# A change to a kernel

A Trainium2 kernel in raw Bass. Each change is traced through the code before it is run; then its result is given, and at the end why.

## The inputs

From the reference program:

~~~python
kernel_name = 'mk_adaln_d1_jaxref_r8_cbb38b'
_drawn_inputs = setup_inputs
def setup_inputs(seed: int=0):
    np.random.seed(seed)
    _w = jnp.asarray
    def _L0_attn_setup():
        import jax, jax.numpy as jnp
        import numpy as np
        import math
        D = 128
        H = 16
        HEAD_D = D // H
        T = 256
        B = 4
        key = jax.random.key(seed)
        k1, k2, k3 = jax.random.split(key, 3)
        x = jax.random.normal(k1, (B, T, D), dtype=jnp.float32)
        w_attn = jax.random.normal(k2, (D, D + 2 * HEAD_D), dtype=jnp.float32) * (1.0 / math.sqrt(D))
        w_proj = jax.random.normal(k3, (D, D), dtype=jnp.float32) * (1.0 / math.sqrt(D))
        return {'x': x, 'w_attn': w_attn, 'w_proj': w_proj}
    _L0_attn_in = _L0_attn_setup()
    def _L0_ffn_setup():
        import jax, jax.numpy as jnp
        import numpy as np
        B, S, D, H, E, K = (2, 128, 128, 64, 16, 4)
        HS = 2 * H
        def silu(z):
            return z * jax.nn.sigmoid(z)
        key = jax.random.key(seed)
        ks = jax.random.split(key, 8)
        sc = lambda fan_in: 1.0 / np.sqrt(fan_in)
        x = jax.random.normal(ks[0], (B, S, D), jnp.float32)
        gate_w = jax.random.normal(ks[1], (E, D), jnp.float32) * sc(D)
        ws_in = jax.random.normal(ks[2], (D, HS), jnp.float32) * sc(D)
        vs_in = jax.random.normal(ks[3], (D, HS), jnp.float32) * sc(D)
        ws_out = jax.random.normal(ks[4], (HS, D), jnp.float32) * sc(HS)
        e_win = jax.random.normal(ks[5], (E, D, H), jnp.float32) * sc(D)
        e_vin = jax.random.normal(ks[6], (E, D, H), jnp.float32) * sc(D)
        e_wout = jax.random.normal(ks[7], (E, H, D), jnp.float32) * sc(H)
        return {'x': x, 'gate_w': gate_w, 'ws_in': ws_in, 'vs_in': vs_in, 'ws_out': ws_out, 'e_win': e_win, 'e_vin': e_vin, 'e_wout': e_wout}
    _L0_ffn_in = _L0_ffn_setup()
    _L0_c = _w((lambda *s: np.random.randn(*s).astype(np.float32) * 0.05)(2, 128))
    _L0_wmod = _w((lambda *s: np.random.randn(*s).astype(np.float32) * 0.05)(128, 6 * 128) * 128 ** (-0.5))
    _d = {'L0_attn_x': _L0_attn_in['x'], 'L0_attn_w_attn': _L0_attn_in['w_attn'], 'L0_attn_w_proj': _L0_attn_in['w_proj'], 'L0_ffn_gate_w': _L0_ffn_in['gate_w'], 'L0_ffn_ws_in': _L0_ffn_in['ws_in'], 'L0_ffn_vs_in': _L0_ffn_in['vs_in'], 'L0_ffn_ws_out': _L0_ffn_in['ws_out'], 'L0_ffn_e_win': _L0_ffn_in['e_win'], 'L0_ffn_e_vin': _L0_ffn_in['e_vin'], 'L0_ffn_e_wout': _L0_ffn_in['e_wout'], 'L0_c': _L0_c, 'L0_wmod': _L0_wmod}
    _x0 = _d['L0_attn_x']
    _d['L0_attn_x'] = jax.random.normal(jax.random.fold_in(jax.random.key(seed), 1), (2, 1024, 128), dtype=_x0.dtype)
    del _x0
    return _d
def setup_inputs(seed=0):
    import zlib
    import numpy as np
    out = dict(_drawn_inputs(seed))
    spreads = {}
    factors = {}
    for name, (base, spread) in spreads.items():
        noise = np.random.default_rng([zlib.crc32(name.encode()), seed]).standard_normal(out[name].shape)
        drawn = base * np.exp(spread * noise) if base else spread * noise
        out[name] = jnp.asarray(drawn.astype(out[name].dtype))
    for name, factor in factors.items():
        out[name] = (out[name] * factor).astype(out[name].dtype)
    return out
~~~

## The kernel

This version passes the check below. Parts that the changes do not touch are left out, as marked.

~~~python
import concourse.bass as bass
from concourse import mybir
from contextlib import ExitStack
def adaln_attention_moe_kernel(nc, x_d, w_attn_d, w_proj_d, gate_d, ws_in_d, vs_in_d, ws_out_d,
                               e_win_d, e_vin_d, e_wout_d, c_d, wmod_d, out_d):
    f32, bf16, f32r = mybir.dt.float32, mybir.dt.bfloat16, mybir.dt.float32r
    ALU, ACT, AX = mybir.AluOpType, mybir.ActivationFunctionType, mybir.AxisListType
    B, T, D = x_d.shape
    P = 128
    HD = (w_attn_d.shape[1] - D) // 2
    H = D // HD
    E, _, F = e_win_d.shape
    TOPK = 4
    TB = T // P
    NU = B * TB
    CH = 4 * P
    NC = B * T // CH
    CB = T // CH
    G = 4
    HG = H // G
    GORDER = (0, 2, 1, 3)
    SCALE = float(HD) ** -0.5
    EPS = 1e-5
    LOW = -3.0e38
    NS, NM, NPB = 3, 3, 3
    FC = E * F // P
    EC = P // F
    Q = 64
    HH = H // 2
    NPAIR = HH // 2
    PRODUCTS = ((0, 2), (0, 1), (1, 1), (0, 0), (1, 0), (2, 0))
    KROWS = len(PRODUCTS) * HD
    MROWS, SROWS = 2 * KROWS, 2 * KROWS + 4
    LO_ROWS, MID_ROWS = HD, 3 * HD
    CHUNKS = [c for half in range(CB) for c in range(half, NC, CB)]
    LAST = CHUNKS[-1]
    order = [u for c in CHUNKS for u in (range(4 * c + 3, 4 * c - 1, -1) if c == LAST else range(4 * c, 4 * c + 4))]
    place = {u: p for p, u in enumerate(order)}
    turn_of = {c: i for i, c in enumerate(CHUNKS)}
    jobs = []
# ... lines 41 to 51 left out
    blocks = [(u, kt, i == 0, i == u % TB) for u in order for i, kt in enumerate([u % TB, *range(u % TB)])]
    first_block = {u: next(n for n, x in enumerate(blocks) if x[0] == u) for u in order}
    last_block = {u: first_block[u] + u % TB for u in order}
    STEP = 0.87
    MAX_LEAD, MAX_RATE = 9.0, 0.74
    SPACE = {"shift": 1.3, "oT": 1.7, "yT": 1.2, "proj": 1.4, "h2": 1.6, "route": 1.3, "combT": 1.3, "turn": 1.5, "gates": 1.3,
             "hT": 1.6, "q0": 2.6, "q1": 2.6, "k": 2.6, "v": 1.2, "gated": 0.0}
    RANK = ("shift", "gates", "proj", "yT", "oT", "hT", "q0", "q1", "k", "v", "h2", "route", "combT", "turn", "down")
    plan = []
    side, smalls, vins = [], [], []
    st = dict(now=0.0, job=0, spent=0.0, free=0.0, ffn=0, up=0, h_ready={}, down=None)
    def then(x):
        kind, a = x[0], (*x, None)[1]
        now = st["now"]
        if kind == "split_max":
            smalls.append((now + 1.6, ("shift", a)))
        elif kind == "oT":
            smalls.append((now + 1.9, ("yT", a)))
        elif kind == "yT":
            smalls.append((now + 1.3, ("proj", a)))
        elif kind == "proj":
            if place[a] % 4 == 3:
                side.append((now + 0.5, ("norm2", a // 4)))
        elif kind == "norm2":
            smalls.append((now + 4.0, ("h2", a)))
        elif kind == "h2":
            side.append((now + 1.6, ("h2_split", a)))
            smalls.append((now + 1.6, ("route", a)))
            st["h_ready"][turn_of[a]] = now + 5.0
        elif kind == "route":
            side.append((now + 1.4, ("pick", a)))
        elif kind == "pick":
            smalls.append((now + 3.2, ("combT", a)))
        elif kind == "combT":
            side.append((now + 3.6, ("spread", a)))
        elif kind == "norm":
            smalls.append((now + 4.0, ("hT", a)))
        elif kind == "hT":
            smalls.append((now + 1.6, ("q0", a)))
        elif kind in ("q0", "q1"):
            side.append((now + 1.6, ("q_rest", a, int(kind[1]))))
            smalls.append((now + 2.6, ("q1" if kind == "q0" else "k", a)))
        elif kind == "k":
            side.append((now + 1.6, ("k_rest", a)))
            side.append((now + 2.6, ("k_mid", a)))
            side.append((now + 5.2, ("k_set", a)))
            smalls.append((now + 2.6, ("v", a)))
        elif kind == "spread":
            for f in range(1, FC + 1):
                side.append((now + 14.0 + 1.9 * f, ("gate", a, f)))
        elif kind == "gate":
            vins.append((now + 1.7, ("vin", a, x[2])))
        elif kind == "vin" and x[2] == FC:
            smalls.append((now + 1.0, ("down", a)))
        elif kind == "gated":
            smalls.append((now + 1.0, ("turn", a)))
    def emit(x):
        plan.append(x)
        then(x)
    def maxes():
        while vins and vins[0][0] <= st["now"]:
            emit(vins.pop(0)[1])
        while st["job"] < len(jobs) and st["spent"] <= st["now"] * MAX_RATE + MAX_LEAD:
            one_max()
    def one_max():
        j = st["job"]
        st["job"] += 1
        st["spent"] += 0.07 + 0.565 * jobs[j][5] * jobs[j][7] / CH
        plan.append(("max", j))
        if j == last_job[jobs[j][0]]:
            emit(("split_max", jobs[j][0]))
    def others():
        for x in sorted(side):
            if x[0] <= st["now"]:
                side.remove(x)
                emit(x[1])
        if st["down"]:
            c, f = st["down"]
            plan.append(("down", c, f))
            st["down"] = (c, f + 1)
            if f == FC:
                st["down"] = None
                st["free"] = st["now"] + 1.0
                side.append((st["now"] + 0.9, ("gated", c)))
                st["ffn"] += 1
            return
        ripe = sorted((x for x in smalls if x[0] <= st["now"]), key=lambda x: (RANK.index(x[1][0]), x[0]))
        if ripe and st["now"] >= st["free"]:
            x = ripe[0]
            smalls.remove(x)
            if x[1][0] == "down":
                st["down"] = (x[1][1], 0)
                return others()
            emit(x[1])
            st["free"] = st["now"] + SPACE[x[1][0]]
    def step(cost):
        st["now"] += cost
        maxes()
        others()
    c0, c1 = CHUNKS[0], CHUNKS[1]
    plan += [("stats", c0), ("silu",), ("norm", c0), ("cond",), ("stats", c1), ("norm", c1)]
    plan += [("hT", c0), ("q0", c0), ("q_rest", c0, 0), ("q1", c0), ("q_rest", c0, 1), ("k", c0), ("k_rest", c0), ("k_mid", c0), ("v", c0), ("k_set", c0)]
    plan += [("place", j) for j in range(2 * NPAIR)]
    side += [(3.0, ("k_set", c1)), (4.0, ("stats", CHUNKS[2])), (6.0, ("stats", CHUNKS[3]))]
    smalls += [(5.0, ("gates",))]
    side += [(8.0, ("norm", CHUNKS[2])), (90.0, ("norm", CHUNKS[3])), (2.0, ("fetch",)), (20.0, ("w_split", 0)),
             (24.0, ("w_split", 1)), (27.0, ("w_split", 2)), (10.0, ("picker",))]
    def through_shift(u):
        while st["job"] <= last_job[u]:
            one_max()
        while ("shift", u) not in plan:
            x = next(x for x in smalls if x[1] == ("shift", u))
            smalls.remove(x)
            emit(x[1])
    def max_of(u):
        while st["job"] <= last_job[u]:
            one_max()
# ... lines 169 to 177 left out
    for n, (u, kt, first, last) in enumerate(blocks):
# ... lines 179 to 185 left out
                if f == 0:
                    vins.append((st["now"] + 2.0, ("vin", CHUNKS[k], 0)))
            st["up"] += 1
        for g in GORDER:
            plan.append(("scores", n, g))
            step(STEP)
        if n:
            plan.append(("pv", n - 1))
            if blocks[n - 1][3]:
                plan.append(("evac", blocks[n - 1][0]))
                smalls.append((st["now"] + 2.0, ("oT", blocks[n - 1][0])))
    plan += [("pv", len(blocks) - 1), ("evac", order[-1])]
    k = st["up"]
    while side or smalls or vins or st["down"]:
# ... lines 200 to 228 left out
    q_no = {x[1]: n for n, x in enumerate(x for x in plan if x[0] == "q0")}
# ... lines 230 to 233 left out
    with ctx:
        def sb(name, shape, dt):
            return ctx.enter_context(nc.sbuf_tensor(name, shape, dt))
        def sem(name):
            return ctx.enter_context(nc.semaphore(name))
        xs = sb("xs", [P, NU, D], f32)
        xn = sb("xn", [P, 2, 4, D], f32)
        hT = sb("hT", [P, NC, CH], f32)
# ... lines 242 to 256 left out
        rowno, colno = sb("rowno", [P, 1], f32), sb("colno", [P, Q, 2], f32)
        has_mid, has_lo, is_one = sb("has_mid", [P, 1], f32), sb("has_lo", [P, 1], f32), sb("is_one", [P, 1], f32)
        k_hi_part = sb("k_hi_part", [P, CH], bf16)
        k_rest = sb("k_rest", [P, CH], f32)
# ... lines 261 to 271 left out
        qp = [sb(f"qp{i}", [Q, 2, CH, 2], bf16) for i in range(3)]
        placer = sb("placer", [Q, 3, NPAIR, MROWS], bf16)
        q_left = sb("q_left", [Q, CH, 2], f32)
        qa = sb("qa", [P, B, NPAIR, 2 * T], bf16)
        k_all = sb("k_all", [P, CH], bf16)
        ka = sb("ka", [P, 2, B, T], bf16)
        in_group = sb("in_group", [P, 4], f32)
        va = sb("va", [P, NU, 32], f32)
        mn = sb("mn", [P, 2, 2, 2, 2, NPAIR], f32)
        shift = sb("shift", [P, 2, 4, 2, NPAIR], bf16)
        shiftT = sb("shiftT", [32, 2, P], bf16)
        pr = sb("pr", [P, NPB, G, CH], f32)
        osb = sb("osb", [P, 2, CH], f32)
# ... lines 285 to 287 left out
        ident = sb("ident", [P, P], f32)
        identb = sb("identb", [P, P], bf16)
        onehot = sb("onehot", [P, Q, 2], bf16)
        tri = sb("tri", [P, Q], bf16)
        SENT = E + TOPK
# ... lines 293 to 297 left out
        comb_d = nc.dram_tensor("comb_rows", [NC, E, CH], f32, kind="Internal").ap()
        bank = [ctx.enter_context(nc.psum_tensor(f"bank{i}", [P, CH], f32)) for i in range(8)]
        s_bank, m_bank, o_bank = bank[0:NS], bank[NS:NS + NM], bank[6]
# ... lines 301 to 304 left out
        q_in = [sem(f"q_in{c}") for c in range(NC)]
        shift_in = [sem(f"shift_in{u}") for u in range(NU)]
        consts, wk_ready, rows_ready, cleared = sem("consts"), sem("wk_ready"), sem("rows_ready"), sem("cleared")
        placer_ready = sem("placer_ready")
        tri_ready, picker_ready = sem("tri_ready"), sem("picker_ready")
        dve, pool = sem("dve"), sem("pool")
        stats_ready, rstd_ready, xn_ready = sem("stats_ready"), sem("rstd_ready"), sem("xn_ready")
# ... lines 312 to 314 left out
        q_hi, k_hi, q_parts, k_mid, k_left, k_done = (
            sem("q_hi"), sem("k_hi"), sem("q_parts"), sem("k_mid"), sem("k_left"),
            sem("k_done"))
        s_ready, s_read, m_ready, m_read = sem("s_ready"), sem("s_read"), sem("m_ready"), sem("m_read")
        max_split, masked = sem("max_split"), sem("masked")
# ... lines 320 to 326 left out
        def placed(j):
            half, r = divmod(j, NPAIR)
            q0 = 2 * (c0 % CB * CH) + half * CH
            return qa[0:MROWS, c0 // CB, r, q0:q0 + CH]
        block = ctx.enter_context(nc.Block())
        @block.sync
        def _(sp):
            xv = x_d.rearrange("b (t p) d -> p (b t) d", p=P)
            sp.dma_start(xs[:, 4 * c0:4 * c0 + 4, :], xv[:, 4 * c0:4 * c0 + 4, :]).then_inc(x_in[c0], 16)
            sp.dma_start(w_attn[:, :], w_attn_d).then_inc(w_attn_in, 16)
            for c in CHUNKS[1:]:
                sp.dma_start(xs[:, 4 * c:4 * c + 4, :], xv[:, 4 * c:4 * c + 4, :]).then_inc(x_in[c], 16)
            sp.dma_start(gate_w[:, :], gate_d).then_inc(gate_in, 16)
            sp.dma_start(w_proj[:, :], w_proj_d).then_inc(w_proj_in, 16)
            for x in plan:
                kind = x[0]
                if kind == "q_rest" and x[2] and x[1] != c0:
                    c = x[1]
                    b, t0 = c // CB, c % CB * CH
                    sp.wait_ge(q_hi, 2 * q_no[c] + 2)
                    for i in range(3):
                        if i == 1:
                            sp.wait_ge(q_parts, q_no[c] + 1)
                        for n in range(len(PRODUCTS)):
                            if PRODUCTS[n][0] == i:
                                for hf in range(2):
                                    r = KROWS * hf + n * HD
                                    sp.dma_start(qa[r:r + HD, b, :, 2 * t0:2 * t0 + 2 * CH],
                                                 qp[i][32 * hf:32 * hf + 32, q_no[c] % 2, :, :]).then_inc(q_in[c], 16)
                elif kind == "fetch":
                    for i, w_d in enumerate((e_win_d, e_vin_d)):
                        sp.dma_start(sl[:, 2 * i:2 * i + 2, :].rearrange("p s (e f) -> p (s e) f", f=F),
                                     w_d.rearrange("e d f -> d e f")).then_inc(w_in, 16)
                    sp.dma_start(w_out[:, 1:, :], e_wout_d.rearrange("(c s) f d -> (s f) c d", s=EC)).then_inc(w_in, 16)
                    sp.dma_start(sl[:, 4, 0:P], ws_in_d).then_inc(w_in, 16)
                    sp.dma_start(sl[:, 4, P:2 * P], vs_in_d).then_inc(w_in, 16)
                    sp.dma_start(w_out[:, 0, :], ws_out_d).then_inc(w_in, 16)
                elif kind == "shift":
                    u = x[1]
                    b, t = u // TB, u % TB
                    sp.wait_ge(small_read[at[x]], use[x] + 1)
                    for hf in range(2):
                        for a in range(2):
                            r, s = MROWS + 2 * hf, 8 * (2 * hf + a)
                            q0 = 2 * (t * P + Q * a)
                            sp.dma_start(qa[r:r + 2, b, :, q0:q0 + 2 * Q],
                                         shiftT[s:s + 8, place[u] % 2, :]).then_inc(shift_in[u], 16)
                elif kind == "combT" and x[1] != LAST:
                    c = x[1]
                    sp.wait_ge(small_read[at[x]], use[x] + 1)
                    sp.dma_start(comb_d[c], combT[:, turn_of[c] % 2, :]).then_inc(comb_out[c], 16)
                elif kind == "spread":
                    c = x[1]
                    sp.wait_ge(comb_out[c], 16)
                    if turn_of[c]:
                        sp.wait_ge(gated_up, FC * turn_of[c])
                    rows = comb_d[c].rearrange("(f s) t -> s f t", s=EC)
                    for s in range(EC):
                        sp.dma_start(comb_wide[F * s:F * s + F, :, :],
                                     rows[s].unsqueeze(0).broadcast_to([F, FC, CH])).then_inc(comb_in[c], 16)
                elif kind == "turn":
                    c = x[1]
                    ov = out_d.rearrange("b (t p) d -> p (b t) d", p=P)
                    sp.wait_ge(small_read[at[x]], use[x] + 1)
                    sp.dma_start(ov[:, 4 * c:4 * c + 4, :], xs[:, 4 * c:4 * c + 4, :]).then_inc(out_sent[c], 16)
            for c in range(NC):
                sp.wait_ge(out_sent[c], 16)
        @block.gpsimd
        def _(gp):
            steps = [0]
            def own(ins):
                steps[0] += 1
                ins.then_inc(pool, 1)
                gp.wait_ge(pool, steps[0])
            def split(hi, lo, whole, done):
                own(gp.tensor_copy(hi, whole))
                gp.tensor_tensor(lo, whole, hi, ALU.subtract).then_inc(done, 1)
# ... lines 404 to 411 left out
            for x in plan:
                kind = x[0]
                if kind in ("norm", "norm2"):
# ... lines 415 to 433 left out
                    if x == ("norm", c0):
                        gp.iota(colno[:, :, :], pattern=[[1, Q], [0, 2]], base=0, channel_multiplier=0,
                                allow_small_or_imprecise_dtypes=True).then_inc(rows_ready, 1)
                        own(gp.memset(va[:, :, :], 0.0))
                        gp.memset(va[:, :, HD:HD + 1], 1.0).then_inc(cleared, 1)
                        gp.wait_ge(consts, 1)
                        gp.tensor_copy(identb[:, :], ident[:, :]).then_inc(consts, 1)
                        own(gp.tensor_scalar(in_group[:, 2:3], rowno[:, :], float(MROWS), None, ALU.is_ge))
                        own(gp.tensor_scalar(in_group[:, 3:4], rowno[:, :], float(MROWS + 2), None, ALU.is_lt))
                        own(gp.tensor_tensor(in_group[:, 2:3], in_group[:, 2:3], in_group[:, 3:4], ALU.mult))
                        own(gp.tensor_scalar(in_group[:, 3:4], rowno[:, :], float(KROWS), None, ALU.is_lt))
                        own(gp.tensor_tensor(in_group[:, 0:1], in_group[:, 2:3], in_group[:, 3:4], ALU.add))
                        gp.tensor_scalar(in_group[:, 1:2], in_group[:, 0:1], -1.0, 1.0, ALU.mult, ALU.add
                                         ).then_inc(rows_ready, 1)
                        gp.wait_ge(rows_ready, 3)
                        own(gp.memset(placer[:, :, :, :], 0.0))
                        for n, (i, j) in enumerate(PRODUCTS):
                            for r in range(NPAIR):
                                rows = placer[:, i, r, :].rearrange("p (f n d) -> p f n d", f=2, d=HD)[:, :, n, :]
                                ins = gp.affine_select(out=rows, in_=rows, compare_op=ALU.not_equal, fill=1.0, base=-r,
                                                       pattern=[[-HD * NPAIR, 2], [-NPAIR, HD]], channel_multiplier=1)
                        ins.then_inc(placer_ready, 1)
                        gp.wait_ge(placer_ready, 1)
                elif kind == "cond":
# ... lines 458 to 462 left out
                    own(gp.tensor_scalar(gs[:, 0, :], gs[:, 0, :], 0.25, None, ALU.max))
                    gp.tensor_tensor(gs[:, 0, :], gs[:, 0, :], gs[:, 1, :], ALU.mult).then_inc(gs_ready, 1)
                elif kind == "gates":
                    gp.wait_ge(small_read[at[x]], use[x] + 1)
# ... lines 467 to 472 left out
                    gp.tensor_tensor(w_projg[:, :, :], gw[:, 0, :, :], w_proj[:, :].unsqueeze(1).broadcast_to([P, B, D]),
                                     ALU.mult).then_inc(projg_ready, 1)
                elif kind == "q_rest" and x[1] != c0 and x[2]:
                    c = x[1]
                    k = q_no[c]
                    gp.wait_ge(small_read[at["q0", c]], use["q0", c] + 1)
                    gp.wait_ge(small_read[at["q1", c]], use["q1", c] + 1)
                    own(gp.tensor_copy(qp[1][:, k % 2, :, :], q_left[:, :, :]))
                    gp.tensor_tensor(qp[2][:, k % 2, :, :], q_left[:, :, :], qp[1][:, k % 2, :, :], ALU.subtract
# ... lines 482 to 527 left out
        def _(act):
            act.dma_start(cT[:, :], c_d.rearrange("b d -> d b"), allow_slow_non_contiguous=True).then_inc(c_in, 16)
            act.dma_start(wmod[:, :, :], wmod_d.rearrange("k (j d) -> k j d", j=6)).then_inc(wmod_in, 16)
            for x in plan:
# ... lines 532 to 535 left out
                elif kind in ("hT", "h2"):
# ... lines 537 to 539 left out
                    if kind == "hT":
                        act.wait_ge(small_read[at["cond",]], use["cond",] + 1)
                    else:
                        act.wait_ge(gs_ready, 1)
# ... lines 544 to 546 left out
                elif kind in ("q0", "q1"):
# ... lines 548 to 550 left out
                    if k == 2:
                        act.wait_ge(m_read, in_m["place", 2 * NPAIR - 1] + 1)
                    elif k > 2:
                        act.wait_ge(q_in[CHUNKS[k - 2]], 12 * 16)
                    act.activation(qp[0][:, k % 2, :, int(kind[1])], small[at[x]][0:Q, :], ACT.Copy).then_inc(q_hi, 1)
                elif kind == "place" and x[1] % 2 == 0:
                    k = in_s[x]
                    act.wait_ge(s_ready, k + 1)
                    act.activation(placed(x[1]), s_bank[k % NS][0:MROWS, :], ACT.Copy).then_inc(s_read, 1)
                elif kind == "k":
                    c = x[1]
                    k = q_no[c]
                    act.wait_ge(small_ready[at[x]], use[x] + 1)
                    act.wait_ge(rows_ready, 4)
                    if k:
                        act.wait_ge(small_read[at["k", CHUNKS[k - 1]]], use["k", CHUNKS[k - 1]] + 1)
                    act.activation(k_hi_part[:, :], small[at[x]][:, :], ACT.Copy, scale=has_mid[:, :]).then_inc(k_hi, 1)
                elif kind == "k_mid":
                    c = x[1]
                    k = q_no[c]
                    act.wait_ge(small_read[at["k", c]], use["k", c] + 1)
                    if k:
                        act.wait_ge(k_left, k)
                    act.activation(k_mid_part[:, :], k_rest[:, :], ACT.Copy, scale=has_lo[:, :]).then_inc(k_mid, 1)
                elif kind == "shift":
                    u = x[1]
                    act.wait_ge(small_ready[at[x]], use[x] + 1)
                    if place[u] >= 2:
                        act.wait_ge(shift_in[order[place[u] - 2]], 64)
                    act.activation(shiftT[:, place[u] % 2, :], small[at[x]][0:32, 0:P // 2].bitcast(bf16),
                                   ACT.Copy).then_inc(small_read[at[x]], 1)
                elif kind == "scores":
# ... lines 583 to 625 left out
        def _(v):
            steps = [0]
            def own(ins):
                steps[0] += 1
                ins.then_inc(dve, 1)
                v.wait_ge(dve, steps[0])
            for x in plan:
# ... lines 633 to 661 left out
                elif kind == "cond":
# ... lines 663 to 674 left out
                    own(v.tensor_copy(mod[:, :, :], small[at[x]][:, 0:6 * B].rearrange("p (j b) -> p j b", b=B)))
                    v.tensor_scalar(mod[:, 1, :], mod[:, 1, :], 1.0, None, ALU.add).then_inc(small_read[at[x]], 1)
                    v.wait_ge(rows_ready, 2)
                    v.tensor_scalar(onehot[:, :, :], colno[:, :, :], rowno[:, 0:1], None, ALU.is_equal)
                    v.tensor_scalar(tri[:, :], colno[:, :, 0], rowno[:, 0:1], LOW, ALU.is_gt, ALU.mult).then_inc(tri_ready, 1)
                    v.wait_ge(rows_ready, 3)
                    v.wait_ge(tri_ready, 1)
                    own(v.tensor_scalar(has_mid[:, :], rowno[:, :], float(KROWS), -float(KROWS), ALU.is_ge, ALU.mult))
                    own(v.tensor_tensor(rowno[:, :], rowno[:, :], has_mid[:, :], ALU.add))
                    v.tensor_scalar(has_mid[:, :], rowno[:, :], float(MID_ROWS), None, ALU.is_lt)
                    v.tensor_scalar(has_lo[:, :], rowno[:, :], float(LO_ROWS), None, ALU.is_lt)
                    v.tensor_scalar(is_one[:, :], rowno[:, :], float(KROWS), None, ALU.is_ge).then_inc(rows_ready, 1)
                elif kind == "gates":
                    v.wait_ge(small_ready[at[x]], use[x] + 1)
                    v.tensor_copy(gateT[:, :], small[at[x]][:, B * D:B * D + E])
                    v.tensor_copy(gw[:, 0, :, :], small[at[x]][:, 0:B * D].rearrange("p (b d) -> p b d", b=B)
                                  ).then_inc(small_read[at[x]], 1)
                elif kind == "q_rest":
# ... lines 693 to 700 left out
                    if c == c0 and s:
                        v.wait_ge(small_read[at["q0", c]], use["q0", c] + 1)
                        v.wait_ge(small_read[at[q]], use[q] + 1)
                        own(v.tensor_copy(qp[1][:, k % 2, :, :], q_left[:, :, :]))
                        v.tensor_tensor(qp[2][:, k % 2, :, :], q_left[:, :, :], qp[1][:, k % 2, :, :], ALU.subtract
                                        ).then_inc(q_parts, 1)
                elif kind == "k_rest":
# ... lines 708 to 712 left out
                    v.scalar_tensor_tensor(k_rest[:, :], small[at["k", c]][:, :], is_one[:, :], k_hi_part[:, :],
                                           ALU.add, ALU.subtract).then_inc(small_read[at["k", c]], 1)
                elif kind == "k_mid" and x[1] == c0:
                    v.wait_ge(k_mid, 1)
                    v.tensor_tensor(k_all[:, :], k_rest[:, :], k_mid_part[:, :], ALU.subtract).then_inc(k_left, 1)
                elif kind == "k_set":
                    c = x[1]
                    b, t0 = c // CB, c % CB * CH
                    v.wait_ge(k_left, q_no[c] + 1)
                    for hf in range(2):
                        ins = v.tensor_scalar(ka[:, hf, b, t0:t0 + CH], k_all[:, :], in_group[:, hf:hf + 1], None, ALU.mult)
                    ins.then_inc(k_done, 1)
                elif kind == "v":
# ... lines 726 to 730 left out
                elif kind == "place" and x[1] % 2:
                    k = in_m[x]
                    v.wait_ge(m_ready, k + 1)
                    v.tensor_copy(placed(x[1]), m_bank[k % NM][0:MROWS, :]).then_inc(m_read, 1)
                elif kind == "max":
                    u, a, part, hf, r, n, k0, w, m = jobs[x[1]]
                    k = in_m[x]
                    v.wait_ge(m_ready, k + 1)
                    if x[1] and jobs[x[1] - 1][0] != u and place[u] >= 2:
                        v.wait_ge(max_split, place[u] - 1)
                    v.tensor_reduce(mn[:, place[u] % 2, part, hf, a, r:r + n],
                                    m_bank[k % NM][:, 0:n * w].rearrange("p (n w) -> p n w", w=w), AX.X, ALU.max, negate=True
                                    ).then_inc(m_read, 1)
                elif kind == "split_max":
                    u = x[1]
                    s = place[u] % 2
                    v.wait_ge(m_read, in_m["max", last_job[u]] + 1)
                    whole = mn[:, s, 0, :, :, :].rearrange("p f a r -> p (f a) r")
                    if u % TB * P >= CH:
                        own(v.tensor_tensor(whole, whole, mn[:, s, 1, :, :, :].rearrange("p f a r -> p (f a) r"), ALU.min))
                    if place[u] >= 2:
                        before = ("shift", order[place[u] - 2])
                        v.wait_ge(small_ready[at[before]], use[before] + 1)
                    own(v.tensor_copy(shift[:, s, :, 0, :], whole))
                    v.tensor_tensor(shift[:, s, :, 1, :], whole, shift[:, s, :, 0, :], ALU.subtract).then_inc(max_split, 1)
                elif kind == "oT":
                    u = x[1]
                    p = place[u] % 2
# ... lines 759 to 765 left out
                    v.tensor_tensor(y[:, p, :].rearrange("p (g h d) -> p h g d", h=HG, g=G), o[:, :, :, 0:HD],
                                    r.unsqueeze(3).broadcast_to([P, HG, G, HD]), ALU.mult).then_inc(small_read[at[x]], 1)
                elif kind == "proj":
                    u = x[1]
                    v.wait_ge(small_ready[at[x]], use[x] + 1)
                    v.tensor_tensor(xs[:, u, :], xs[:, u, :], small[at[x]][:, 0:D], ALU.add).then_inc(small_read[at[x]], 1)
                    v.wait_ge(small_read[at[x]], use[x] + 1)
                    own(v.bn_stats(stat6[:, u, :], xs[:, u, :]))
# ... lines 774 to 802 left out
                elif kind == "vin":
# ... lines 804 to 811 left out
                    v.wait_ge(m_ready, k + 1)
                    v.tensor_tensor(sl[:, f, :], sl[:, f, :], m_bank[k % NM][:, :], ALU.mult).then_inc(m_read, 1)
                elif kind == "turn":
                    c = x[1]
                    v.wait_ge(small_ready[at[x]], use[x] + 1)
                    v.tensor_tensor(xs[:, 4 * c:4 * c + 4, :], small[at[x]][:, :].rearrange("p (t d) -> p t d", d=D),
                                    xs[:, 4 * c:4 * c + 4, :], ALU.add).then_inc(small_read[at[x]], 1)
        @block.tensor
        def _(pe):
            def mm(out, lhsT, rhs, start=True, stop=True):
                return pe.matmul(out, lhsT, rhs, start=start, stop=stop, skip_group_check=True)
            def small_free(x):
                if use[x]:
                    pe.wait_ge(small_read[at[x]], use[x])
            PARTS = ((0, 0), (1, 0), (0, 1))
            pe.wait_ge(consts, 1)
            for x in plan:
                kind = x[0]
                if kind == "cond":
                    small_free(x)
                    pe.wait_ge(wmod_in, 16)
                    pe.wait_ge(csil_ready, 1)
# ... lines 834 to 851 left out
                elif kind in ("q0", "q1"):
                    c, s = x[1], int(kind[1])
                    pe.wait_ge(small_read[at["hT", c]], use["hT", c] + 1)
                    small_free(x)
                    pe.wait_ge(wk_ready, 1)
                    mm(small[at[x]][0:Q, :], wq[:, Q * s:Q * s + Q], hT[:, c, :]).then_inc(small_ready[at[x]], 1)
                elif kind == "k":
                    c = x[1]
                    pe.wait_ge(wk_ready, 2)
                    small_free(x)
                    mm(small[at[x]][:, :], wk[:, :], hT[:, c, :]).then_inc(small_ready[at[x]], 1)
                elif kind == "v":
                    c = x[1]
# ... lines 865 to 868 left out
                elif kind == "max":
# ... lines 870 to 872 left out
                    if x[1] == 0:
                        pe.wait_ge(tri_ready, 1)
                    if x[1] == 0 or jobs[x[1] - 1][0] // 4 != u // 4:
                        if u // 4 != c0:
                            pe.wait_ge(q_in[u // 4], 12 * 16)
                        pe.wait_ge(k_done, q_no[u // 4] + 1)
                    if u // 4 == c0 and (x[1] == 0 or jobs[x[1] - 1][0] != u):
                        half = u % 4 // 2
                        pe.wait_ge(s_read, in_s["place", NPAIR * half + NPAIR - 2] + 1)
                        pe.wait_ge(m_read, in_m["place", NPAIR * half + NPAIR - 1] + 1)
                    if k >= NM:
                        pe.wait_ge(m_read, k - NM + 1)
                    to = m_bank[k % NM][:, 0:n * w].rearrange("p (n w) -> p n w", w=w)
                    q0 = t * P + Q * a
# ... lines 887 to 893 left out
                elif kind == "place":
# ... lines 895 to 898 left out
                    if x[1] % 2:
                        k, to, done = in_m[x], m_bank[in_m[x] % NM], m_ready
                        if k >= NM:
                            pe.wait_ge(m_read, k - NM + 1)
                    else:
                        k, to, done = in_s[x], s_bank[in_s[x] % NS], s_ready
# ... lines 905 to 911 left out
                elif kind == "shift":
                    u = x[1]
                    pe.wait_ge(max_split, split_no[u] + 1)
                    pe.wait_ge(consts, 2)
                    small_free(x)
                    pe.transpose(small[at[x]][0:32, 0:P // 2].bitcast(bf16),
                                 shift[:, place[u] % 2, :, :, :].rearrange("p x s r -> p (x s r)"), identb[:, :]
                                 ).then_inc(small_ready[at[x]], 1)
                elif kind == "scores":
                    n, g = x[1:]
                    u, kt, first, last = blocks[n]
                    b, t = u // TB, u % TB
                    k = in_s[x]
                    if first and g == GORDER[0]:
                        pe.wait_ge(shift_in[u], 64)
                    if k >= NS:
                        pe.wait_ge(s_read, k - NS + 1)
                    r0 = g % 2 * 2
# ... lines 930 to 942 left out
                elif kind == "vin":
                    c, f = x[1:]
                    k = in_m[x]
                    pe.wait_ge(m_read, k - NM + 1)
                    for n, (i, j) in enumerate(PARTS):
                        ins = mm(m_bank[k % NM][:, :], up_parts[:, i, f, 1, :], hT_parts[:, turn_of[c] % 2, j, :],
# ... lines 949 to 1025 left out
_INS = ["L0_attn_x", "L0_attn_w_attn", "L0_attn_w_proj", "L0_ffn_gate_w", "L0_ffn_ws_in", "L0_ffn_vs_in",
        "L0_ffn_ws_out", "L0_ffn_e_win", "L0_ffn_e_vin", "L0_ffn_e_wout", "L0_c", "L0_wmod"]
def kernel(**inputs):
# ... lines 1029 to 1034 left out
    for name in _INS:
        a = _np.ascontiguousarray(inputs[name])
        arrays[f"in_{name}"] = a
        args.append(nc.dram_tensor(f"in_{name}", a.shape, _mybir.dt.from_np(a.dtype), kind="ExternalInput").ap())
    x = inputs["L0_attn_x"]
    args.append(nc.dram_tensor("out_x", x.shape, _mybir.dt.float32, kind="ExternalOutput").ap())
# ... lines 1041 to 1044 left out
~~~

## The check

Each version is built for the chip and then run in the instruction-level simulator with its race detector on. The run must end, and the outputs must be finite and agree with the reference within bounds. A version can fail by a data race, a semaphore race, a deadlock, NaN or inf, wrong values, a read of memory that it has not written, or a refusal by the build. The simulator fills memory that was never written with NaN and refuses most reads of bytes that still belong to an earlier tile.

## Change 1, to the kernel above

~~~diff
--- before.py
+++ after.py
@@ -29,9 +29,9 @@
     HH = H // 2
     NPAIR = HH // 2
     PRODUCTS = ((0, 2), (0, 1), (1, 1), (0, 0), (1, 0), (2, 0))
-    KROWS = len(PRODUCTS) * HD
-    MROWS, SROWS = 2 * KROWS, 2 * KROWS + 4
-    LO_ROWS, MID_ROWS = HD, 3 * HD
+    MROWS = len(PRODUCTS) * 2 * HD
+    SROWS = MROWS + 4
+    LO_ROWS, MID_ROWS = 2 * HD, 6 * HD
     CHUNKS = [c for half in range(CB) for c in range(half, NC, CB)]
     LAST = CHUNKS[-1]
     order = [u for c in CHUNKS for u in (range(4 * c + 3, 4 * c - 1, -1) if c == LAST else range(4 * c, 4 * c + 4))]
@@ -53,13 +53,13 @@
     first_block = {u: next(n for n, x in enumerate(blocks) if x[0] == u) for u in order}
     last_block = {u: first_block[u] + u % TB for u in order}
     STEP = 0.87
-    MAX_LEAD, MAX_RATE = 9.0, 0.74
+    LEAD = 9
     SPACE = {"shift": 1.3, "oT": 1.7, "yT": 1.2, "proj": 1.4, "h2": 1.6, "route": 1.3, "combT": 1.3, "turn": 1.5, "gates": 1.3,
              "hT": 1.6, "q0": 2.6, "q1": 2.6, "k": 2.6, "v": 1.2, "gated": 0.0}
     RANK = ("shift", "gates", "proj", "yT", "oT", "hT", "q0", "q1", "k", "v", "h2", "route", "combT", "turn", "down")
     plan = []
     side, smalls, vins = [], [], []
-    st = dict(now=0.0, job=0, spent=0.0, free=0.0, ffn=0, up=0, h_ready={}, down=None)
+    st = dict(now=0.0, step=0, next_vin=0.0, job=0, free=0.0, ffn=0, up=0, h_ready={}, down=None)
     def then(x):
         kind, a = x[0], (*x, None)[1]
         now = st["now"]
@@ -108,15 +108,25 @@
     def emit(x):
         plan.append(x)
         then(x)
+    first_step = [G * first_block[u] for u in order]
+    cost = [0.07 + 0.565 * j[5] * j[7] / CH for j in jobs]
+    due = []
+    for p, u in enumerate(order):
+        mine = [j for j in range(len(jobs)) if jobs[j][0] == u]
+        spent, total = 0.0, sum(cost[j] for j in mine)
+        begin = first_step[p - 1] - LEAD if p else -99
+        for j in mine:
+            due.append(begin + spent / total * (first_step[p] - LEAD - begin))
+            spent += cost[j]
     def maxes():
-        while vins and vins[0][0] <= st["now"]:
+        if vins and max(vins[0][0], st["next_vin"]) <= st["now"]:
             emit(vins.pop(0)[1])
-        while st["job"] < len(jobs) and st["spent"] <= st["now"] * MAX_RATE + MAX_LEAD:
+            st["next_vin"] = st["now"] + 1.7
+        while st["job"] < len(jobs) and due[st["job"]] <= st["step"]:
             one_max()
     def one_max():
         j = st["job"]
         st["job"] += 1
-        st["spent"] += 0.07 + 0.565 * jobs[j][5] * jobs[j][7] / CH
         plan.append(("max", j))
         if j == last_job[jobs[j][0]]:
             emit(("split_max", jobs[j][0]))
@@ -149,8 +159,9 @@
         maxes()
         others()
     c0, c1 = CHUNKS[0], CHUNKS[1]
-    plan += [("stats", c0), ("silu",), ("norm", c0), ("cond",), ("stats", c1), ("norm", c1)]
-    plan += [("hT", c0), ("q0", c0), ("q_rest", c0, 0), ("q1", c0), ("q_rest", c0, 1), ("k", c0), ("k_rest", c0), ("k_mid", c0), ("v", c0), ("k_set", c0)]
+    plan += [("stats", c0), ("silu",), ("norm", c0), ("warm", 11), ("cond",), ("warm", 2), ("stats", c1), ("norm", c1)]
+    plan += [("hT", c0), ("warm", 3), ("q0", c0), ("q_rest", c0, 0), ("q1", c0), ("q_rest", c0, 1)]
+    plan += [("k", c0), ("k_rest", c0), ("k_mid", c0), ("v", c0), ("k_set", c0), ("warm", 8)]
     plan += [("place", j) for j in range(2 * NPAIR)]
     side += [(3.0, ("k_set", c1)), (4.0, ("stats", CHUNKS[2])), (6.0, ("stats", CHUNKS[3]))]
     smalls += [(5.0, ("gates",))]
@@ -186,14 +197,15 @@
                 if f == 0:
                     vins.append((st["now"] + 2.0, ("vin", CHUNKS[k], 0)))
             st["up"] += 1
-        for g in GORDER:
+        for i, g in enumerate(GORDER):
+            if n and i == G - 1:
+                plan.append(("pv", n - 1))
+                if blocks[n - 1][3]:
+                    plan.append(("evac", blocks[n - 1][0]))
+                    smalls.append((st["now"] + 1.0, ("oT", blocks[n - 1][0])))
             plan.append(("scores", n, g))
+            st["step"] += 1
             step(STEP)
-        if n:
-            plan.append(("pv", n - 1))
-            if blocks[n - 1][3]:
-                plan.append(("evac", blocks[n - 1][0]))
-                smalls.append((st["now"] + 2.0, ("oT", blocks[n - 1][0])))
     plan += [("pv", len(blocks) - 1), ("evac", order[-1])]
     k = st["up"]
     while side or smalls or vins or st["down"]:
@@ -275,10 +287,10 @@
         qa = sb("qa", [P, B, NPAIR, 2 * T], bf16)
         k_all = sb("k_all", [P, CH], bf16)
         ka = sb("ka", [P, 2, B, T], bf16)
-        in_group = sb("in_group", [P, 4], f32)
+        in_group = sb("in_group", [P, 9], f32)
         va = sb("va", [P, NU, 32], f32)
         mn = sb("mn", [P, 2, 2, 2, 2, NPAIR], f32)
-        shift = sb("shift", [P, 2, 4, 2, NPAIR], bf16)
+        shift = sb("shift", [P, 2, 2, 2, 2, NPAIR], bf16)
         shiftT = sb("shiftT", [32, 2, P], bf16)
         pr = sb("pr", [P, NPB, G, CH], f32)
         osb = sb("osb", [P, 2, CH], f32)
@@ -349,10 +361,8 @@
                             sp.wait_ge(q_parts, q_no[c] + 1)
                         for n in range(len(PRODUCTS)):
                             if PRODUCTS[n][0] == i:
-                                for hf in range(2):
-                                    r = KROWS * hf + n * HD
-                                    sp.dma_start(qa[r:r + HD, b, :, 2 * t0:2 * t0 + 2 * CH],
-                                                 qp[i][32 * hf:32 * hf + 32, q_no[c] % 2, :, :]).then_inc(q_in[c], 16)
+                                sp.dma_start(qa[2 * HD * n:2 * HD * (n + 1), b, :, 2 * t0:2 * t0 + 2 * CH],
+                                             qp[i][:, q_no[c] % 2, :, :]).then_inc(q_in[c], 16)
                 elif kind == "fetch":
                     for i, w_d in enumerate((e_win_d, e_vin_d)):
                         sp.dma_start(sl[:, 2 * i:2 * i + 2, :].rearrange("p s (e f) -> p (s e) f", f=F),
@@ -365,12 +375,10 @@
                     u = x[1]
                     b, t = u // TB, u % TB
                     sp.wait_ge(small_read[at[x]], use[x] + 1)
-                    for hf in range(2):
-                        for a in range(2):
-                            r, s = MROWS + 2 * hf, 8 * (2 * hf + a)
-                            q0 = 2 * (t * P + Q * a)
-                            sp.dma_start(qa[r:r + 2, b, :, q0:q0 + 2 * Q],
-                                         shiftT[s:s + 8, place[u] % 2, :]).then_inc(shift_in[u], 16)
+                    for a in range(2):
+                        q0 = 2 * (t * P + a * Q)
+                        sp.dma_start(qa[MROWS:SROWS, b, :, q0:q0 + P],
+                                     shiftT[16 * a:16 * a + 16, place[u] % 2, :]).then_inc(shift_in[u], 16)
                 elif kind == "combT" and x[1] != LAST:
                     c = x[1]
                     sp.wait_ge(small_read[at[x]], use[x] + 1)
@@ -438,18 +446,23 @@
                         gp.memset(va[:, :, HD:HD + 1], 1.0).then_inc(cleared, 1)
                         gp.wait_ge(consts, 1)
                         gp.tensor_copy(identb[:, :], ident[:, :]).then_inc(consts, 1)
-                        own(gp.tensor_scalar(in_group[:, 2:3], rowno[:, :], float(MROWS), None, ALU.is_ge))
-                        own(gp.tensor_scalar(in_group[:, 3:4], rowno[:, :], float(MROWS + 2), None, ALU.is_lt))
-                        own(gp.tensor_tensor(in_group[:, 2:3], in_group[:, 2:3], in_group[:, 3:4], ALU.mult))
-                        own(gp.tensor_scalar(in_group[:, 3:4], rowno[:, :], float(KROWS), None, ALU.is_lt))
-                        own(gp.tensor_tensor(in_group[:, 0:1], in_group[:, 2:3], in_group[:, 3:4], ALU.add))
-                        gp.tensor_scalar(in_group[:, 1:2], in_group[:, 0:1], -1.0, 1.0, ALU.mult, ALU.add
+                        own(gp.memset(in_group[:, 2:9], 1.0))
+                        even = in_group[:, 2:8]
+                        own(gp.affine_select(out=even, in_=even, compare_op=ALU.is_ge, fill=0.0, base=-HD,
+                                             pattern=[[-2 * HD, 6]], channel_multiplier=1))
+                        own(gp.affine_select(out=even, in_=even, compare_op=ALU.is_ge, fill=0.0, base=2 * HD - 1,
+                                             pattern=[[2 * HD, 6]], channel_multiplier=-1))
+                        own(gp.tensor_scalar(in_group[:, 8:9], rowno[:, :], float(MROWS + 2), None, ALU.is_ge))
+                        for n in range(6):
+                            own(gp.tensor_tensor(in_group[:, 8:9], in_group[:, 8:9], in_group[:, 2 + n:3 + n], ALU.add))
+                        gp.tensor_copy(in_group[:, 1:2], in_group[:, 8:9])
+                        gp.tensor_scalar(in_group[:, 0:1], in_group[:, 8:9], -1.0, 1.0, ALU.mult, ALU.add
                                          ).then_inc(rows_ready, 1)
                         gp.wait_ge(rows_ready, 3)
                         own(gp.memset(placer[:, :, :, :], 0.0))
                         for n, (i, j) in enumerate(PRODUCTS):
                             for r in range(NPAIR):
-                                rows = placer[:, i, r, :].rearrange("p (f n d) -> p f n d", f=2, d=HD)[:, :, n, :]
+                                rows = placer[:, i, r, 2 * HD * n:2 * HD * (n + 1)].rearrange("p (f d) -> p f d", f=2)
                                 ins = gp.affine_select(out=rows, in_=rows, compare_op=ALU.not_equal, fill=1.0, base=-r,
                                                        pattern=[[-HD * NPAIR, 2], [-NPAIR, HD]], channel_multiplier=1)
                         ins.then_inc(placer_ready, 1)
@@ -551,7 +564,7 @@
                     if k == 2:
                         act.wait_ge(m_read, in_m["place", 2 * NPAIR - 1] + 1)
                     elif k > 2:
-                        act.wait_ge(q_in[CHUNKS[k - 2]], 12 * 16)
+                        act.wait_ge(q_in[CHUNKS[k - 2]], len(PRODUCTS) * 16)
                     act.activation(qp[0][:, k % 2, :, int(kind[1])], small[at[x]][0:Q, :], ACT.Copy).then_inc(q_hi, 1)
                 elif kind == "place" and x[1] % 2 == 0:
                     k = in_s[x]
@@ -576,7 +589,7 @@
                     u = x[1]
                     act.wait_ge(small_ready[at[x]], use[x] + 1)
                     if place[u] >= 2:
-                        act.wait_ge(shift_in[order[place[u] - 2]], 64)
+                        act.wait_ge(shift_in[order[place[u] - 2]], 32)
                     act.activation(shiftT[:, place[u] % 2, :], small[at[x]][0:32, 0:P // 2].bitcast(bf16),
                                    ACT.Copy).then_inc(small_read[at[x]], 1)
                 elif kind == "scores":
@@ -677,13 +690,9 @@
                     v.wait_ge(rows_ready, 2)
                     v.tensor_scalar(onehot[:, :, :], colno[:, :, :], rowno[:, 0:1], None, ALU.is_equal)
                     v.tensor_scalar(tri[:, :], colno[:, :, 0], rowno[:, 0:1], LOW, ALU.is_gt, ALU.mult).then_inc(tri_ready, 1)
-                    v.wait_ge(rows_ready, 3)
-                    v.wait_ge(tri_ready, 1)
-                    own(v.tensor_scalar(has_mid[:, :], rowno[:, :], float(KROWS), -float(KROWS), ALU.is_ge, ALU.mult))
-                    own(v.tensor_tensor(rowno[:, :], rowno[:, :], has_mid[:, :], ALU.add))
                     v.tensor_scalar(has_mid[:, :], rowno[:, :], float(MID_ROWS), None, ALU.is_lt)
                     v.tensor_scalar(has_lo[:, :], rowno[:, :], float(LO_ROWS), None, ALU.is_lt)
-                    v.tensor_scalar(is_one[:, :], rowno[:, :], float(KROWS), None, ALU.is_ge).then_inc(rows_ready, 1)
+                    v.tensor_scalar(is_one[:, :], rowno[:, :], float(MROWS), None, ALU.is_ge).then_inc(rows_ready, 1)
                 elif kind == "gates":
                     v.wait_ge(small_ready[at[x]], use[x] + 1)
                     v.tensor_copy(gateT[:, :], small[at[x]][:, B * D:B * D + E])
@@ -745,14 +754,14 @@
                     u = x[1]
                     s = place[u] % 2
                     v.wait_ge(m_read, in_m["max", last_job[u]] + 1)
-                    whole = mn[:, s, 0, :, :, :].rearrange("p f a r -> p (f a) r")
                     if u % TB * P >= CH:
-                        own(v.tensor_tensor(whole, whole, mn[:, s, 1, :, :, :].rearrange("p f a r -> p (f a) r"), ALU.min))
+                        own(v.tensor_tensor(mn[:, s, 0, :, :, :], mn[:, s, 0, :, :, :], mn[:, s, 1, :, :, :], ALU.min))
+                    whole = mn[:, s, 0, :, :, :].rearrange("p f a r -> p a f r")
                     if place[u] >= 2:
                         before = ("shift", order[place[u] - 2])
                         v.wait_ge(small_ready[at[before]], use[before] + 1)
-                    own(v.tensor_copy(shift[:, s, :, 0, :], whole))
-                    v.tensor_tensor(shift[:, s, :, 1, :], whole, shift[:, s, :, 0, :], ALU.subtract).then_inc(max_split, 1)
+                    own(v.tensor_copy(shift[:, s, :, :, 0, :], whole))
+                    v.tensor_tensor(shift[:, s, :, :, 1, :], whole, shift[:, s, :, :, 0, :], ALU.subtract).then_inc(max_split, 1)
                 elif kind == "oT":
                     u = x[1]
                     p = place[u] % 2
@@ -827,7 +836,10 @@
             pe.wait_ge(consts, 1)
             for x in plan:
                 kind = x[0]
-                if kind == "cond":
+                if kind == "warm":
+                    for i in range(x[1]):
+                        mm(m_bank[NM - 1][:, 0:P], ident[:, :], ident[:, :])
+                elif kind == "cond":
                     small_free(x)
                     pe.wait_ge(wmod_in, 16)
                     pe.wait_ge(csil_ready, 1)
@@ -874,7 +886,7 @@
                         pe.wait_ge(tri_ready, 1)
                     if x[1] == 0 or jobs[x[1] - 1][0] // 4 != u // 4:
                         if u // 4 != c0:
-                            pe.wait_ge(q_in[u // 4], 12 * 16)
+                            pe.wait_ge(q_in[u // 4], len(PRODUCTS) * 16)
                         pe.wait_ge(k_done, q_no[u // 4] + 1)
                     if u // 4 == c0 and (x[1] == 0 or jobs[x[1] - 1][0] != u):
                         half = u % 4 // 2
@@ -915,7 +927,7 @@
                     pe.wait_ge(consts, 2)
                     small_free(x)
                     pe.transpose(small[at[x]][0:32, 0:P // 2].bitcast(bf16),
-                                 shift[:, place[u] % 2, :, :, :].rearrange("p x s r -> p (x s r)"), identb[:, :]
+                                 shift[:, place[u] % 2, :, :, :, :].rearrange("p a f s r -> p (a f s r)"), identb[:, :]
                                  ).then_inc(small_ready[at[x]], 1)
                 elif kind == "scores":
                     n, g = x[1:]
@@ -923,7 +935,7 @@
                     b, t = u // TB, u % TB
                     k = in_s[x]
                     if first and g == GORDER[0]:
-                        pe.wait_ge(shift_in[u], 64)
+                        pe.wait_ge(shift_in[u], 32)
                     if k >= NS:
                         pe.wait_ge(s_read, k - NS + 1)
                     r0 = g % 2 * 2
~~~

### Trace

1. The hunks, in order.
- Constants: `KROWS` goes; `MROWS = 96`, `SROWS = 100`, `LO_ROWS = 16`, `MID_ROWS = 48` (HD = 8).
- Planner: `MAX_RATE` and `spent` give way to `LEAD`, `due` and `step`; vins are spaced by 1.7; `warm` items are added; `pv`/`evac` move before the fourth `scores`.
- Buffers: `in_group` widens to 9 columns; `shift` becomes [P,2,2,2,2,NPAIR].
- SP: six q DMAs per chunk (`q_in`) and two shift DMAs per unit (`shift_in`).
- Pool: a new `in_group` build and new `placer` slices.
- ACT and PE: wait counts become 96 and 32.
- DVE: two waits and two `rowno` writes leave "cond"; `split_max` is reindexed.
- PE: `warm` matmuls into `m_bank[2]`; the transpose view changes.

2. Row layout. Is the k side consistent with the q side? Row is now 16n + 8f + d. Product 0 uses k part 2, rows 0..15, and `has_lo` is rowno < 16. Products 1 and 2 use part 1, so `has_mid` is rowno < 48. `is_one` is rowno >= 96. The old code reached the same classes by subtracting 48 once from `rowno` on rows 48 and up. The new constants match the new layout.

3. `in_group`. The first `affine_select` keeps p - 8 - 16n >= 0, the second 15 + 16n - p >= 0, so column 2+n is 1 on rows 16n+8..16n+15, the second half. Column 8 starts as p >= 98 and adds the six columns, each under `own`. Column 1 is that sum and column 0 is one minus it: rows 96 and 97 go to group 0, rows 98 and 99 to group 1. Columns 2..8 are written by the memset before being read. `k_set` reads `in_group` after `k_left`, which follows `k_mid` and ACT's `act.wait_ge(rows_ready, 4)`; all four increments are needed for 4.

4. The q copy. The source is 64 partitions by 1024, the destination 16 × 4 × 1024. Source partition 32f + 4d + r goes to row 16n + 8f + d, pair r. `placer` fills 1 where p - r - 32f - 4d = 0, at column 16n + 8f + d: the same mapping for c0. Six DMAs add 96, and both waits are `len(PRODUCTS) * 16` = 96.

5. The shift copy. `shift` free order is a, f, s, r, so transposed row 16a + 8f + 4s + r. DMA a takes rows 16a..16a+15 into qa[96:100], four partitions (f, s) by four pairs by 128 columns. Row 96 + 2f + s agrees with step 3. Two DMAs give 32, and the ACT and PE waits are 32. The source view "p a f r" has three free dimensions, as does the output; the passing `oT` multiply already gives `tensor_tensor` operands with three free dimensions. `max_split` still follows both writes.

6. Planner. Can DVE meet `split_max` at place p before `shift` of place p-2 is in the plan? The tightest small cases: first steps are 0, 4, 12, 24, 40, 44, 52. Place 2 splits near step 3, shift 0 is due by step 0. Place 6 splits near 43, shift 4 by step 40. Place 5 splits near 35, shift 3 by 24. The order holds if the left-out lines call `through_shift` before a unit's first block. A max of a unit in chunk 1 begins near step 55, clock about 48, while its norm is planned at 8.0, and its q and k follow by about 30. For the last chunk the max begins near step 143, clock past 124, norm at 90. `due` is monotone over places since each range begins where the previous ends. No cycle appears.

7. `pv(n-1)` now precedes the fourth score of block n. The scores of n-1 are all earlier in the plan, so the exps it needs are issued before. `evac` follows it. The waits inside are left out; the printed order offers no cycle.

8. `warm` writes `m_bank[2][:, 0:P]` from `ident`, after `pe.wait_ge(consts, 1)`. FP32 matmul output into one bank is legal. The first reader of that bank is a later `place`, whose matmul follows on the same queue; the Trainium skill's PSUM page states matmuls complete in program order and `first_mm` overwrites. Whether `small` shares this bank is in left-out lines.

9. The removed DVE block. The old code had `v.wait_ge(rows_ready, 3)` before the DVE increment on `is_one`. The data reason was the overwrite of `rowno`, which is gone, so Pool and DVE now only read it: no data race. What of the count itself? Increments of `rows_ready`: `colno` iota on Pool, one more consistent with `v.wait_ge(rows_ready, 2)` (left out, presumably the rowno iota), the final `in_group` operation on Pool, and `is_one` on DVE.

10. Values by hand. DVE passes `rows_ready` >= 2 as soon as the `colno` iota is done, then issues `onehot`, `tri`, `has_mid`, `has_lo`, `is_one`, the last incrementing. Pool meanwhile runs two memsets of va, identb, then memset, two selects, a compare, six adds, a copy, a scale. Then comes the retained `gp.wait_ge(rows_ready, 3)`. The value 3 can now be reached as two Pool increments plus the scale, or as two Pool increments plus DVE's `is_one`. Does anything order them? DVE's only wait in between is for 2; `tri_ready` goes toward PE; Pool waits on nothing of DVE's there. Before the change, DVE could increment only after seeing 3, so Pool's wait had a single meaning. Now either increment can meet it.

11. Does the early pass hurt data? After it Pool runs `memset(placer)` and `affine_select`, which do not touch `in_group`. Values stay right; the fault is one of the semaphore's meaning alone. `act.wait_ge(rows_ready, 4)` remains unambiguous.

12. Remaining places. `own` sequences on DVE lose two steps, and `steps` counts itself. `in_group` grows 20 bytes per partition. `KROWS` has no printed remaining use; left-out lines are not judged.

13. Weighing: layout, DMA counts and plan order hold. The fault met first is at "norm" of c0 on Pool: `gp.wait_ge(rows_ready, 3)` can be met by DVE's `is_one` increment or by Pool's own, unordered. It exists on every schedule as a missing order. The forecast is a semaphore race; the doubt is whether the detector objects when Pool's own increment precedes its wait.

Verdict before the run: it fails with a semaphore race (chance of passing: 31 in 100).

### Result

The version failed with a semaphore race.

~~~text
SemaphoreRace: Pool (I-209) waits for semaphore $131 rows_ready >= 3, which can be met by DVE (I-1705) (incremented it to 3) and also by Pool (I-207) (incremented it to 4): on hardware the wait may pass after either.
~~~

## Trying a fix

Step 10 found it: Pool I-209 is the wait for `rows_ready` 3, DVE I-1705 the `is_one` increment to 3, Pool I-207 the `in_group` scale, reaching 4. A repair must put DVE's increment after Pool's; the deleted DVE wait for 3 does.

~~~diff
--- before.py
+++ after.py
@@ -691,4 +691,5 @@
                     v.tensor_scalar(onehot[:, :, :], colno[:, :, :], rowno[:, 0:1], None, ALU.is_equal)
                     v.tensor_scalar(tri[:, :], colno[:, :, 0], rowno[:, 0:1], LOW, ALU.is_gt, ALU.mult).then_inc(tri_ready, 1)
+                    v.wait_ge(rows_ready, 3)
                     v.tensor_scalar(has_mid[:, :], rowno[:, :], float(MID_ROWS), None, ALU.is_lt)
                     v.tensor_scalar(has_lo[:, :], rowno[:, :], float(LO_ROWS), None, ALU.is_lt)
~~~

DVE's `is_one` increment now follows Pool's third, the one Pool's wait counts, so 3 has one meaning and 4 still means both finished. The printed Pool build of `in_group` waits on nothing from DVE, so no cycle appears. The `rowno` rewrites and the `tri_ready` wait stay out. The main risk is a second fault behind the first: `warm` sharing a bank with `small`, or the new plan order in left-out lines. Chance of passing: 83 in 100.

The patched version passed the check.

The run confirms that the restored `v.wait_ge(rows_ready, 3)` ends the race, and the check found no second fault behind it; the patched version was not run on a chip. It cures the fault with more order than needed: `has_mid` and `has_lo` wait too, though only the increment on `is_one` needs the order. "A repair must" is too strong: a separate semaphore would also do. "The `rowno` rewrites" is wrong: only one deleted operation wrote `rowno`.

## Why change 1 failed

An increment that a `wait_ge` does not count is safe if ordered after that wait or after all the increments it counts. The deleted DVE wait gave the second order.

On a chip, passing early would release only the memset of `placer` and its selects. They touch neither `in_group` nor `rowno`, and ACT's wait for 4 needed every increment. By the printed code only the checker objects; not run on a chip.

The trace in hindsight. The forecast was right. Step 10 decided it, after step 9 listed the increments of `rows_ready`. One detail of step 1 is false: of the two DVE operations that leave "cond" only one writes `rowno`, and the other writes `has_mid`; the forecast does not rest on it, and step 9 speaks rightly of one overwrite. Step 9's rowno iota, step 6's `through_shift` calls, step 7's waits inside `pv` and step 8's bank of `small` rested on left-out lines. The result settles step 13's doubt: the checker objects to the ambiguous wait. The patched version, which passed, keeps the layout, DMA counts, `warm` matmuls and plan order, so steps 2 to 8 are supported as far as the check goes.

To carry over. When a wait is removed because its data hazard is gone, check whether it also ordered increments of one shared counting semaphore. Each remaining wait on an intermediate value must still be met by one set of increments.
